# A change to a kernel

A Trainium2 kernel in raw Bass. Each change is traced through the code before it is run; then its result is given, and at the end why.

## The inputs

From the reference program:

~~~python
kernel_name = 'mk_flamingo_gated_d1_seqx_r4_f7a218'
~~~

The reference program's inputs, by name, type and shape:

~~~text
x: float32 [16, 112, 256]
ctx_1024: float32 [16, 375, 256]
mask_BxS2_bk0: bool [16, 375]
g_xattn: float32 [1]
g_ffn: float32 [1]
L0_xattn_ln_x_w: float32 [256]
L0_xattn_ln_x_b: float32 [256]
L0_xattn_ln_l_w: float32 [256]
L0_xattn_ln_l_b: float32 [256]
L0_xattn_Wq: float32 [256, 512]
L0_xattn_Wkv: float32 [256, 1024]
L0_xattn_q_scale: float32 [64]
L0_xattn_k_scale: float32 [64]
L0_xattn_Wo: float32 [512, 256]
L0_xattn_ln_o_w: float32 [256]
L0_xattn_ln_o_b: float32 [256]
L0_ffn_Wg: float32 [256, 8]
L0_ffn_W1: float32 [8, 256, 1024]
L0_ffn_b1: float32 [8, 1024]
L0_ffn_W2: float32 [8, 1024, 256]
L0_ffn_b2: float32 [8, 256]
~~~

## The kernel

This version passes the check below. Parts that the changes do not touch are left out, as marked.

~~~python
from contextlib import ExitStack
import concourse.bass as bass
from concourse import mybir
ALU = mybir.AluOpType
ACT = mybir.ActivationFunctionType
AX = mybir.AxisListType
F32 = mybir.dt.float32
F32R = mybir.dt.float32r
BF16 = mybir.dt.bfloat16
F16 = mybir.dt.float16
I32 = mybir.dt.int32
U32 = mybir.dt.uint32
U8 = mybir.dt.uint8
P = 128
LN_EPS = 1e-5
# ... lines 16 to 21 left out
class Slot:
    def __init__(self, half, par, batches, steady=False):
        self.half, self.par, self.steady = half, par, steady
        self.s = s = 2 * half + par
        self.norm = steady or 0 <= s + 2 < batches
        self.project = steady or 0 <= s + 1 < batches
        self.heads = steady or 0 <= s < batches
        self.tail = steady or 0 <= s - 1 < batches
        self.gate = steady or 0 <= s - 2 < batches
    def at(self, k):
        return self.s + k, (self.par + k) % 2, self.half + (self.par + k) // 2
# ... lines 33 to 35 left out
):
    B, S, D = x.shape
    M = ctx_1024.shape[1]
    DH = q_scale.shape[0]
    INNER = Wq.shape[1]
    H = INNER // DH
    E, _, FF = W1.shape
    KD = D // P
    KI = INNER // P
    KF = FF // P
    R = 3
    CP = M // R
    KEYS = M + S
    KT = 4
    KR = (KEYS + KT - 1) // KT
    KP = KR * KT
    TOK = B * S
    CAP = TOK * 2 // E
    ST = CAP // S
# ... lines 55 to 57 left out
    assert CP * R == M and ST * S == CAP and B * E == P and KEYS < 512
# ... lines 59 to 80 stand in the diff
        eng.wait_ge(sem, count)
    def run_slots(eng, do):
        for slot in FIRST:
# ... lines 84 to 87 left out
        for slot in LAST:
            do(slot)
    with ExitStack() as stack:
        def sb(name, shape, dt=F32):
            return stack.enter_context(nc.sbuf_tensor(name, shape, dt))
        def ps(name, shape, dt=F32):
            return stack.enter_context(nc.psum_tensor(name, shape, dt))
        def sem(name):
            return stack.enter_context(nc.semaphore(name))
        diff = sb("diff", [P, P], I32)
        same = sb("same", [P, P], I32)
        ident = sb("ident", [P, P])
        ident_b = sb("ident_b", [P, P], BF16)
# ... lines 101 to 104 left out
        minus_half = sb("minus_half", [P, 8])
        raw1 = sb("raw1", [P, KD * FF])
        raw2 = sb("raw2", [P, KF * D])
        wg = sb("wg", [P, KD, E])
# ... lines 109 to 111 left out
        qk_scale = sb("qk_scale", [P, 1])
        b1_rows = sb("b1_rows", [E * KF, P])
        b1T = sb("b1T", [P, E * KF])
        b2_all = sb("b2_all", [S, E, D])
        logits = sb("logits", [S, B * E])
        x1 = sb("x1", [S, 2, D])
        x2 = sb("x2", [S, 2, D])
# ... lines 119 to 146 left out
        xT = sb("xT", [P, 2, KD, KP], F32R)
# ... lines 148 to 152 left out
        kn = sb("kn", [P, 2, INNER])
        qn = sb("qn", [S, INNER])
        kT = sb("kT", [P, 2, 2, KI, KP], F32R)
        qT = sb("qT", [P, 2, 2, KI, S], F32R)
# ... lines 157 to 160 left out
        prob = sb("prob", [S, 2, KP])
# ... lines 162 to 164 left out
        on = sb("on", [S, INNER])
        oT = sb("oT", [P, 2, KI, S], F32R)
        stat_o = sb("stat_o", [S, 6])
        mv_o = sb("mv_o", [S, 2])
        ve_o = sb("ve_o", [S, 1])
        rstd_o = sb("rstd_o", [S, 1])
# ... lines 171 to 175 left out
        x2T = sb("x2T", [P, KD, S])
        stack.close()
        stack = persistent
        tied = sb("tied", [S, B * E])
        score = sb("score", [P, S])
# ... lines 181 to 197 left out
        eq_b = sb("eq_b", [P, S], BF16)
# ... lines 199 to 201 left out
        chosen = sb("chosen", [P, S], BF16)
        chosen_count = sb("chosen_count", [P, 1])
        before_c = sb("before_c", [P, P], BF16)
        eqT = sb("eqT", [S, P], BF16)
        chosenT = sb("chosenT", [S, P], BF16)
# ... lines 207 to 215 left out
        ex = sb("ex", [S, 2, ST, D])
        exT = sb("exT", [P, 2, KD, CAP], F32R)
        w1 = sb("w1", [P, 2, 2, KD, FF], F32R)
        w2 = sb("w2", [P, 2, 2, KF, D], F32R)
        hid = sb("hid", [P, 2, CAP])
        hidT = sb("hidT", [P, 2, KF, CAP], F32R)
# ... lines 222 to 233 stand in the diff
        qk_in = sem("qk_in")
# ... lines 235 to 244 left out
        def settle(eng):
            eng.sem_inc(waited, 1)
# ... lines 247 to 251 left out
        xn_done, z0_done = sem("xn_done"), sem("z0_done")
# ... lines 253 to 259 stand in the diff
        v_full, v_free = sem("v_full"), sem("v_free")
        nm_done = sem("nm_done")
        s_full, neg_done, exp_done = sem("s_full"), sem("neg_done"), sem("exp_done")
        p_full, p_free = sem("p_full"), sem("p_free")
        pv_done = sem("pv_done")
        rden_done, on_done = sem("rden_done"), sem("on_done")
        wo_full, wo_stat, wo_mv, wo_eps, wo_rstd, wo_free = (
# ... lines 267 to 269 left out
        t_high = sem("t_high")
        w_high, w_low = sem("w_high"), sem("w_low")
        v_step = sem("v_step")
        score_full = sem("score_full")
        counted, totalled = sem("counted"), sem("totalled")
        eqT_full, eqT_copied, prefix_full = sem("eqT_full"), sem("eqT_copied"), sem("prefix_full")
        chosen_full, chosenT_copied, place_full = sem("chosen_full"), sem("chosenT_copied"), sem("place_full")
        tied_done, eq_done, chosen_done = sem("tied_done"), sem("eq_done"), sem("chosen_done")
        sig_done = sem("sig_done")
        b1_full, b1_done = sem("b1_full"), sem("b1_done")
        hot_done, id_full, idx_done = sem("hot_done"), sem("id_full"), sem("idx_done")
        ext_full, ext_free = sem("ext_full"), sem("ext_free")
        ext_high = sem("ext_high")
# ... lines 283 to 289 left out
        block = stack.enter_context(nc.Block())
# ... lines 291 to 296 stand in the diff
            return mm
# ... lines 298 to 365 left out
        def _(pool):
# ... lines 367 to 373 left out
            def do(slot):
# ... lines 375 to 389 left out
                def rnorms(m):
# ... lines 391 to 396 left out
                    nc.gpsimd.tensor_tensor(rnorm[0:rows, m, :], ss_max[0:rows, m, :], minus_half[0:rows, 0:H], ALU.pow).then_inc(rn_done, 1)
# ... lines 398 to 409 stand in the diff
                    settle(pool)
                    nc.gpsimd.tensor_scalar(var_eps2[0:S, :], mean_var2[0:S, 1:2], LN_EPS, None, ALU.add).then_inc(eps2_done, 1)
                    wait_for(pool, eps2_done, b + 1)
                    nc.gpsimd.tensor_tensor(rstd2[0:S, :], var_eps2[0:S, :], minus_half[0:S, 0:1], ALU.pow).then_inc(rstd2_done, 1)
# ... lines 414 to 426 stand in the diff
                    nc.gpsimd.tensor_tensor(z[0:S, R, :], z0[0:S, R, :], lat_w[0:S, 0, :], ALU.mult).then_inc(zl_mul, 1)
                    wait_for(pool, zl_mul, b + 1)
                    nc.gpsimd.tensor_tensor(z[0:S, R, :], z[0:S, R, :], lat_w[0:S, 1, :], ALU.add).then_inc(zl_done, 1)
# ... lines 430 to 462 left out
            def lows(e, par):
                wait_for(pool, w1_high, e + 1)
                nc.gpsimd.tensor_tensor(w1[:, par, 1, :, :].rearrange("p k n -> p (k n)"), raw1[:, :],
                                        w1[:, par, 0, :, :].rearrange("p k n -> p (k n)").bitcast(F32),
                                        ALU.subtract).then_inc(w1_low, 1)
                wait_for(pool, w2_high, e + 1)
# ... lines 469 to 475 stand in the diff
            gather(0, 0, 0)
            for par in range(2):
                pool.wait_ge(x1_out[par], 16 * (B // 2 + 1))
# ... lines 479 to 492 left out
        def _(act):
            act.wait_ge(wkv_in, 16)
            nc.scalar.activation(wkv[:, 0, :, :], wkv_raw, ACT.Copy).then_inc(w_high, 1)
            act.wait_ge(wq_in, 16)
            nc.scalar.activation(wq[:, 0, :, :], wq_raw, ACT.Copy).then_inc(w_high, 1)
            def small_products():
                act.wait_ge(small_in, 16 * N_SMALL)
# ... lines 500 to 511 stand in the diff
                wait_for(act, k_full, 5 * b + m + 1)
                wait_for(act, ss_done, 5 * b + (m - 1 if m else 0))
                nc.scalar.activation(sq[0:rows, m % 2, :], bankK[0:rows, 0:INNER], ACT.Square).then_inc(sq_done, 1)
                wait_for(act, kn_done, 5 * b + (m - 2 if m < 2 else m - 1 if m < KT else 0))
                nc.scalar.activation(kraw[0:rows, m % 2 if m < KT else 2, :], bankK[0:rows, 0:INNER], ACT.Copy).then_inc(k_free, 1)
            def empty_v(slot, t):
                b, par, _ = slot.at(1)
                wait_for(act, v_full, KT * b + t + 1)
# ... lines 520 to 527 stand in the diff
                wait_for(act, p_full, H * b + h - 1)
                if h == 0:
                    wait_for(act, rden_done, b - 1)
                nc.scalar.activation(prob[:, h % 2, :], negs[:, h % 2, :], ACT.Exp, bias=least[:, h:h + 1],
                                     scale=-1.0, accum_out=den[:, par, h:h + 1]).then_inc(exp_done, 1)
            def empty_p(n, h):
# ... lines 534 to 574 stand in the diff
                    if h > 0 and slot.heads:
# ... lines 576 to 590 stand in the diff
                        if h == 6:
                            empty_v(slot, 2)
# ... lines 593 to 599 stand in the diff
                wait_for(act, h_full, KF * (e - 1))
                nc.scalar.activation(w1[:, par, 0, :, :].rearrange("p k n -> p (k n)"), raw1[:, :], ACT.Copy).then_inc(w1_high, 1)
                wait_for(act, w2_in, 16 * (e + 1))
                wait_for(act, y_full, 2 * (e - 1))
                nc.scalar.activation(w2[:, par, 0, :, :].rearrange("p k n -> p (k n)"), raw2[:, :], ACT.Copy).then_inc(w2_high, 1)
# ... lines 605 to 611 stand in the diff
                    wait_for(act, hid_done, KF * e + f - 1)
                    nc.scalar.activation(hid[:, f % 2, :], bankS[:, f % 2, 0:CAP], ACT.Gelu,
                                         bias=b1T[:, bass.ds(e * KF + f, 1)]).then_inc(h_free, 1)
            highs(0, 0)
            act.wait_ge(b1_done, 1)
# ... lines 617 to 627 left out
        def _(dve):
# ... lines 629 to 638 left out
            def link(ins):
                n_steps[0] += 1
                ins.then_inc(v_step, 1)
                dve.wait_ge(v_step, n_steps[0])
# ... lines 643 to 686 left out
            def sum_squares(slot, m):
# ... lines 688 to 691 left out
                nc.vector.tensor_reduce(ss[0:rows, m, :], sq[0:rows, m % 2, :].rearrange("p (h d) -> p h d", h=H),
                                        AX.X, ALU.add).then_inc(ss_done, 1)
            def unit(slot, m):
# ... lines 695 to 697 left out
                src = kraw[0:rows, m % 2 if m < KT else 2, :].rearrange("p (h d) -> p h d", h=H)
# ... lines 699 to 705 stand in the diff
                wait_for(dve, k_free, 5 * b + m + 1)
                nc.vector.tensor_tensor(dst.rearrange("p (h d) -> p h d", h=H), src, scale, ALU.mult).then_inc(kn_done, 1)
# ... lines 708 to 733 left out
            def out_stats(slot):
                b, _, _ = slot.at(-1)
                wait_for(dve, wo_full, b + 1)
                nc.vector.bn_stats(stat_o[:, :], bankV[0:S, 0:D]).then_inc(wo_stat, 1)
                wait_for(dve, wo_stat, b + 1)
                settle(dve)
                nc.vector.bn_aggr(mv_o[:, :], stat_o[:, :]).then_inc(wo_mv, 1)
            def out_norm(slot):
                b, _, _ = slot.at(-1)
                wait_for(dve, wo_rstd, b + 1)
                wait_for(dve, yw_done, b)
                nc.vector.tensor_scalar(y_o[:, :], bankV[0:S, 0:D], mv_o[:, 0:1], rstd_o[:, :],
                                        ALU.subtract, ALU.mult).then_inc(wo_free, 1)
# ... lines 747 to 753 left out
            def gate_norm(slot):
                b, par, n = slot.at(-2)
                wait_for(dve, g_rstd, b + 1)
# ... lines 757 to 791 stand in the diff
            def small_products():
                dve.wait_ge(tanh_done, 1)
                dve.wait_ge(small_in, 16 * N_SMALL)
                nc.vector.tensor_scalar(o_w[:, :, :], o_w[:, :, :], tanhs[:, 0:1], None, ALU.mult).then_inc(const_done, 1)
                dve.wait_ge(w_high, 3)
                nc.vector.tensor_tensor(wo[:, 1, :, :], wo_raw, wo[:, 0, :, :].bitcast(F32), ALU.subtract).then_inc(w_low, 1)
            def do(slot):
# ... lines 799 to 803 left out
                for h in range(H):
# ... lines 805 to 820 left out
                    if h == 2:
                        if slot.tail:
                            divide(slot)
                        if slot.project:
                            unit(slot, 0)
# ... lines 826 to 834 stand in the diff
                        if slot.project:
                            unit(slot, 2)
                            sum_squares(slot, 4)
                            low_k(slot, 1)
# ... lines 839 to 847 stand in the diff
                    if h == 6:
# ... lines 849 to 866 stand in the diff
            nc.vector.tensor_scalar(half_i[:, 0, :], key[:, :], 16, None, ALU.arith_shift_right)
            link(nc.vector.tensor_scalar(half_i[:, 1, :], key[:, :], 0xFFFF, None, ALU.bitwise_and))
# ... lines 869 to 902 left out
            with nc.allow_low_precision(reason="counts up to 112 are exact"):
                nc.vector.tensor_scalar(eq_b[:, :], lo_f[:, :], bound[:, :], None, ALU.is_equal, ALU.add,
                                        accum_out=eq_count[:, :]).then_inc(eq_done, 1)
# ... lines 906 to 912 stand in the diff
            link(nc.vector.tensor_scalar(first_eq[:, :], bankS[:, 0, 0:S], earlier[:, :], need[:, :], ALU.add, ALU.is_le))
            link(nc.vector.tensor_tensor(first_eq[:, :], first_eq[:, :], eq_b[:, :], ALU.mult))
            link(nc.vector.tensor_tensor(first_eq[:, :], first_eq[:, :], gt_b[:, :], ALU.add))
            link(nc.vector.tensor_scalar(chosen[:, :], first_eq[:, :], 1.0, None, ALU.mult, ALU.add,
# ... lines 917 to 923 stand in the diff
            dve.wait_ge(sig_done, 1)
            link(nc.vector.tensor_copy(carry[:, :, 2], sig[:, :]))
            link(nc.vector.tensor_tensor(rest[:, :], sig[:, :], carry[:, :, 2], ALU.subtract))
            link(nc.vector.tensor_copy(carry[:, :, 3], rest[:, :]))
# ... lines 928 to 934 stand in the diff
                    "s (b e) c -> s b (e c)", e=E)[:, :, bass.ds(e * 5, 5)]).then_inc(carry_done, 1)
# ... lines 936 to 940 left out
# ... lines 941 to 947 stand in the diff
                    wait_for(dve, h_free, KF * e + f + 1)
                    wait_for(dve, y_full, 2 * e)
                    nc.vector.tensor_copy(hidT[:, 0, f, :], hid[:, f % 2, :]).then_inc(hid_high, 1)
                    wait_for(dve, hid_high, KF * e + f + 1)
# ... lines 952 to 1006 left out
# ... lines 1007 to 1024 stand in the diff
                    last = products(bankK[0:KR, 0:INNER], lambda a: xT[:, a, kc, t * KR:(t + 1) * KR],
                                    lambda a: wkv[:, a, kc, 0:INNER], kc == 0, kc == KD - 1)
                last.then_inc(k_full, 1)
            def queries(slot):
                b, _, _ = slot.at(1)
                wait_for(pe, w_low, 2)
                wait_for(pe, k_free, 5 * b + KT)
                for kc in range(KD):
                    last = products(bankK[0:S, 0:INNER], lambda a: xT[:, a, kc, M:KEYS], lambda a: wq[:, a, kc, :],
                                    kc == 0, kc == KD - 1)
# ... lines 1035 to 1041 stand in the diff
                for kc in range(KD):
                    last = products(bankV[0:KR, 0:INNER], lambda a: xT[:, a, kc, t * KR:(t + 1) * KR],
                                    lambda a: wkv[:, a, kc, INNER:], kc == 0, kc == KD - 1)
                last.then_inc(v_full, 1)
# ... lines 1046 to 1078 stand in the diff
                wait_for(pe, p_free, n)
                if h == 0:
                    wait_for(pe, on_done, b)
                    wait_for(pe, v_free, KT * (b + 1))
# ... lines 1083 to 1085 left out
                last.then_inc(pv_done, 1)
# ... lines 1087 to 1102 stand in the diff
                for c in range(KI):
                    last = products(bankV[0:S, 0:D], lambda a: oT[:, a, c, :], lambda a: wo[:, a, c, :],
                                    c == 0, c == KI - 1)
                last.then_inc(wo_full, 1)
# ... lines 1107 to 1143 stand in the diff
                            transpose_k(slot, 2)
# ... lines 1145 to 1158 left out
                    if slot.project:
# ... lines 1160 to 1175 stand in the diff
                            values(slot, 2)
                        if h == 7:
# ... lines 1178 to 1200 stand in the diff
                for b in range(B):
                    if b % HOT == 0:
                        wait_for(pe, hot_done, e * (B // HOT) + b // HOT + 1)
# ... lines 1204 to 1208 left out
            def transpose_ex(e, par, n):
                wait_for(pe, ex_in[par], 16 * ST * (n + 1))
# ... lines 1211 to 1217 stand in the diff
                wait_for(pe, w1_low, e + 1)
                wait_for(pe, ext_free, 2 * (e + 1))
                for f in range(KF):
                    wait_for(pe, h_free, KF * e + f - 1)
# ... lines 1222 to 1275 left out
~~~

## The check

Each version is built for the chip and then run in the instruction-level simulator with its race detector on. The run must end, and the outputs must be finite and agree with the reference within bounds. A version can fail by a data race, a semaphore race, a deadlock, NaN or inf, wrong values, a read of memory that it has not written, or a refusal by the build. The simulator fills memory that was never written with NaN and refuses most reads of bytes that still belong to an earlier tile.

## Change 1, to the kernel above

~~~diff
--- before.py
+++ after.py
@@ -59,22 +59,25 @@
     tokens = nc.dram_tensor("tokens_scratch", [TOK, D], F32).ap()
     out_rows = out.rearrange("b t d -> (b t) d")
     T_ORDER = ("xT0", "xT1", "x2T", "gate", "kT0", "oT", "kT1", "kT2", "kT3", "qT")
-    def t_present(slot):
-        return [n for n in T_ORDER if (slot.tail if n == "oT" else slot.gate if n in ("x2T", "gate") else slot.project)]
+    def t_bank_of(name):
+        return T_ORDER.index(name) % 2
+    def t_present(slot, bank):
+        return [n for n in T_ORDER[bank::2]
+                if (slot.tail if n == "oT" else slot.gate if n in ("x2T", "gate") else slot.project)]
     FIRST = [Slot(-1, 0, B), Slot(-1, 1, B), Slot(0, 0, B), Slot(0, 1, B)]
     LOOP = (1, B // 2 - 1)
     LAST = [Slot(B // 2 - 1, 0, B), Slot(B // 2 - 1, 1, B), Slot(B // 2, 0, B), Slot(B // 2, 1, B)]
-    START2 = sum(len(t_present(s)) for s in FIRST)
+    def t_before(slot, bank):
+        start = sum(len(t_present(s, bank)) for s in FIRST)
+        if slot.steady or 2 <= slot.s <= B - 1:
+            return start + (slot.s - 2) * (len(T_ORDER) // 2)
+        if slot.s < 2:
+            return sum(len(t_present(s, bank)) for s in FIRST if s.s < slot.s)
+        return start + sum(len(t_present(Slot(s // 2, s % 2, B), bank)) for s in range(2, slot.s))
     def t_number(slot, name):
-        names = t_present(slot)
-        if slot.steady or 2 <= slot.s <= B - 1:
-            before = START2 + (slot.s - 2) * len(T_ORDER)
-        elif slot.s < 2:
-            before = sum(len(t_present(s)) for s in FIRST if s.s < slot.s)
-        else:
-            before = START2 + sum(len(t_present(Slot(s // 2, s % 2, B))) for s in range(2, slot.s))
-        return before + names.index(name) + 1
-    T_ALL = t_number(LAST[-1], "gate")
+        bank = t_bank_of(name)
+        return t_before(slot, bank) + t_present(slot, bank).index(name) + 1
+    T_ALL = [t_before(Slot(B // 2 + 1, 0, B), bank) for bank in range(2)]
     def wait_for(eng, sem, count):
         if isinstance(count, int) and count <= 0:
             return
@@ -222,12 +225,13 @@
         y_b = sb("y_b", [S, ST, D])
         y = sb("y", [S, 2, ST, D])
         bankS = ps("bankS", [P, 2, 512])
-        bankP = ps("bankP", [P, 2, 512])
-        bankT = ps("bankT", [P, 512])
+        bankP = ps("bankP", [P, 512])
+        bankT = [ps("bankT0", [P, 512]), ps("bankT1", [P, 512])]
         bankK = ps("bankK", [P, 512])
         bankV = ps("bankV", [P, 512])
         bankO = ps("bankO", [P, 512])
         bankY = (bankK, bankV)
+        bankX = (bankP, bankT[0])
         raw_in = [sem("raw_in0"), sem("raw_in1")]
         res_in = [sem("res_in0"), sem("res_in1")]
         small_in = sem("small_in")
@@ -253,7 +257,7 @@
         stat2_done, mv2_done, rstd2_done, z0x_done = sem("stat2_done"), sem("mv2_done"), sem("rstd2_done"), sem("z0x_done")
         eps_done, eps2_done = sem("eps_done"), sem("eps2_done")
         zc_mul, zc_done, zl_mul, zl_done = sem("zc_mul"), sem("zc_done"), sem("zl_mul"), sem("zl_done")
-        t_full, t_free = sem("t_full"), sem("t_free")
+        t_full, t_free = [sem("t_full0"), sem("t_full1")], [sem("t_free0"), sem("t_free1")]
         k_full, k_free = sem("k_full"), sem("k_free")
         kn_done = sem("kn_done")
         sq_done, ss_done, max_done, rn_done = sem("sq_done"), sem("ss_done"), sem("max_done"), sem("rn_done")
@@ -291,6 +295,10 @@
         wkv_raw = raw1[:, :].rearrange("p (k n) -> p k n", k=KD)
         wq_raw = raw2[:, 0:KD * INNER].rearrange("p (k n) -> p k n", k=KD)
         wo_raw = raw2[:, KD * INNER:KD * INNER + KI * D].rearrange("p (k n) -> p k n", k=KI)
+        def pieces(n, width, flat=False):
+            if flat:
+                return lambda bank: bank[:, 0:n * width]
+            return lambda bank: bank[:, 0:n * width].rearrange("p (c k) -> p c k", c=n)
         def products(out, lhs, rhs, first, last):
             for n, (a, b) in enumerate(((0, 0), (0, 1), (1, 0))):
                 mm = nc.tensor.matmul(out, lhs(a), rhs(b), start=first and n == 0, stop=last and n == 2)
@@ -398,12 +406,20 @@
                 if slot.project:
                     for m in range(KT + 1):
                         rnorms(m)
+                if slot.tail:
+                    b, par, n = slot.at(-1)
+                    wait_for(pool, wo_mv, b + 1)
+                    settle(pool)
+                    nc.gpsimd.tensor_scalar(ve_o[:, :], mv_o[:, 1:2], LN_EPS, None, ALU.add).then_inc(wo_eps, 1)
+                    wait_for(pool, wo_eps, b + 1)
+                    nc.gpsimd.tensor_tensor(rstd_o[:, :], ve_o[:, :], minus_half[0:S, 0:1], ALU.pow).then_inc(wo_rstd, 1)
                 if slot.norm:
                     b, _, _ = slot.at(2)
                     wait_for(pool, rows_in, 16 * 4)
                     wait_for(pool, z0_done, b + 1)
                     if slot.project:
-                        wait_for(pool, t_full, t_number(slot, "xT1"))
+                        for kc in range(KD):
+                            wait_for(pool, t_full[t_bank_of(f"xT{kc}")], t_number(slot, f"xT{kc}"))
                     w_row = ctx_w[0:CP, 0:1, :].to_broadcast([CP, R, D])
                     nc.gpsimd.tensor_tensor(z[0:CP, 0:R, :], z0[0:CP, 0:R, :], w_row, ALU.mult).then_inc(zc_mul, 1)
                     wait_for(pool, mv2_done, b + 1)
@@ -414,13 +430,6 @@
                     wait_for(pool, zc_mul, b + 1)
                     b_row = ctx_w[0:CP, 1:2, :].to_broadcast([CP, R, D])
                     nc.gpsimd.tensor_tensor(z[0:CP, 0:R, :], z[0:CP, 0:R, :], b_row, ALU.add).then_inc(zc_done, 1)
-                if slot.tail:
-                    b, par, n = slot.at(-1)
-                    wait_for(pool, wo_mv, b + 1)
-                    settle(pool)
-                    nc.gpsimd.tensor_scalar(ve_o[:, :], mv_o[:, 1:2], LN_EPS, None, ALU.add).then_inc(wo_eps, 1)
-                    wait_for(pool, wo_eps, b + 1)
-                    nc.gpsimd.tensor_tensor(rstd_o[:, :], ve_o[:, :], minus_half[0:S, 0:1], ALU.pow).then_inc(wo_rstd, 1)
                 if slot.norm:
                     b, _, _ = slot.at(2)
                     wait_for(pool, z0x_done, b + 1)
@@ -469,7 +478,8 @@
                 nc.gpsimd.tensor_tensor(w2[:, par, 1, :, :].rearrange("p k n -> p (k n)"), raw2[:, :],
                                         w2[:, par, 0, :, :].rearrange("p k n -> p (k n)").bitcast(F32),
                                         ALU.subtract).then_inc(w2_low, 1)
-            pool.wait_ge(t_free, T_ALL)
+            for bank in range(2):
+                pool.wait_ge(t_free[bank], T_ALL[bank])
             lows(0, 0)
             for par in range(2):
                 pool.wait_ge(x2_out[par], 16 * (B // 2 + 1))
@@ -500,12 +510,14 @@
                 nc.scalar.activation(tanhs[:, :], gains[:, :], ACT.Tanh).then_inc(tanh_done, 1)
                 act.wait_ge(wo_in, 16)
                 nc.scalar.activation(wo[:, 0, :, :], wo_raw, ACT.Copy).then_inc(w_high, 1)
-            def empty_t(slot, name, dst, src):
-                wait_for(act, t_full, t_number(slot, name))
-                nc.scalar.activation(dst, src, ACT.Copy).then_inc(t_free, 1)
-            def high_t(slot, name, dst, src, **kw):
-                wait_for(act, t_full, t_number(slot, name))
-                nc.scalar.activation(dst, src, ACT.Copy, **kw).then_inc(t_high, 1)
+            def empty_t(slot, name, dst, cols):
+                bank = t_bank_of(name)
+                wait_for(act, t_full[bank], t_number(slot, name))
+                nc.scalar.activation(dst, cols(bankT[bank]), ACT.Copy).then_inc(t_free[bank], 1)
+            def high_t(slot, name, dst, cols, **kw):
+                bank = t_bank_of(name)
+                wait_for(act, t_full[bank], t_number(slot, name))
+                nc.scalar.activation(dst, cols(bankT[bank]), ACT.Copy, **kw).then_inc(t_high, 1)
             def take_k(slot, m):
                 b, _, _ = slot.at(1)
                 rows = KR if m < KT else S
@@ -520,8 +532,7 @@
                 nc.scalar.activation(V[0:KR, par, t, :], bankV[0:KR, 0:INNER], ACT.Copy).then_inc(v_free, 1)
             def empty_k(slot, t):
                 b, par, _ = slot.at(1)
-                src = bankT[:, 0:KI * KR].rearrange("p (c k) -> p c k", c=KI)
-                high_t(slot, f"kT{t}", kT[:, par, 0, :, t * KR:(t + 1) * KR], src)
+                high_t(slot, f"kT{t}", kT[:, par, 0, :, t * KR:(t + 1) * KR], pieces(KI, KR))
             def exp(slot, h):
                 b, par, _ = slot.at(0)
                 wait_for(act, neg_done, H * b + h + 1)
@@ -534,41 +545,39 @@
                 wait_for(act, p_full, n)
                 wait_for(act, pv_done, n - 2)
                 nc.scalar.activation(pT[0:KR, h % 2, :, :],
-                                     bankP[0:KR, h % 2, 0:KT * S].rearrange("p (t s) -> p t s", t=KT),
+                                     bankP[0:KR, 0:KT * S].rearrange("p (t s) -> p t s", t=KT),
                                      ACT.Copy).then_inc(p_free, 1)
             def do(slot):
                 if not slot.steady and slot.s == 0:
                     small_products()
                 for h in range(H):
-                    if slot.heads:
-                        exp(slot, h)
-                    if slot.project:
-                        if h == 0:
-                            high_t(slot, "xT0", xT[:, 0, 0, 0:KEYS], bankT[:, 0:KEYS])
-                        if h == 1:
-                            take_k(slot, 0)
+                    if h == 0 and slot.project:
+                        high_t(slot, "xT0", xT[:, 0, 0, 0:KEYS], pieces(1, KEYS, flat=True))
                     if h == 2 and slot.gate:
-                        empty_t(slot, "x2T", x2T[:, :, :], bankT[:, 0:KD * S].rearrange("p (k s) -> p k s", k=KD))
-                    if h == 2 and slot.project:
-                        take_k(slot, 2)
+                        empty_t(slot, "x2T", x2T[:, :, :], pieces(KD, S))
                     if h == 3 and slot.gate:
                         b, _, _ = slot.at(-2)
-                        empty_t(slot, "gate", logits[:, bass.ds(b * E, E)], bankT[0:S, 0:E])
+                        empty_t(slot, "gate", logits[:, bass.ds(b * E, E)], lambda bank: bank[0:S, 0:E])
                     if slot.project:
-                        if h == 3:
-                            empty_k(slot, 0)
-                        if h == 4:
-                            take_k(slot, 4)
                         if h == 5:
                             empty_k(slot, 2)
-                            empty_v(slot, 1)
                         if h == 6:
                             empty_k(slot, 3)
                         if h == 7:
                             b, par, _ = slot.at(1)
                             wait_for(act, qk_done, 1)
-                            high_t(slot, "qT", qT[:, par, 0, :, :],
-                                    bankT[:, 0:KI * S].rearrange("p (c s) -> p c s", c=KI), scale=qk_scale[:, 0:1])
+                            high_t(slot, "qT", qT[:, par, 0, :, :], pieces(KI, S), scale=qk_scale[:, 0:1])
+                    if slot.heads:
+                        exp(slot, h)
+                    if slot.project:
+                        if h == 2:
+                            take_k(slot, 2)
+                        if h == 3:
+                            take_k(slot, 3)
+                        if h == 4:
+                            take_k(slot, 4)
+                        if h == 5:
+                            empty_v(slot, 1)
                     b, _, _ = slot.at(0)
                     if h == 0 and slot.tail:
                         empty_p(H * b, H - 1)
@@ -576,15 +585,16 @@
                         empty_p(H * b + h, h - 1)
                     if slot.project:
                         if h == 0:
-                            high_t(slot, "xT1", xT[:, 0, 1, 0:KEYS], bankT[:, 0:KEYS])
+                            high_t(slot, "xT1", xT[:, 0, 1, 0:KEYS], pieces(1, KEYS, flat=True))
                         if h == 1:
+                            take_k(slot, 0)
                             take_k(slot, 1)
                         if h == 2:
                             empty_v(slot, 0)
                         if h == 3:
-                            take_k(slot, 3)
+                            empty_k(slot, 0)
                     if h == 3 and slot.tail:
-                        high_t(slot, "oT", oT[:, 0, :, :], bankT[:, 0:KI * S].rearrange("p (c s) -> p c s", c=KI))
+                        high_t(slot, "oT", oT[:, 0, :, :], pieces(KI, S))
                     if slot.project:
                         if h == 4:
                             empty_k(slot, 1)
@@ -593,7 +603,8 @@
                         if h == 7:
                             empty_v(slot, 3)
             run_slots(act, do)
-            act.wait_ge(t_free, T_ALL)
+            for bank in range(2):
+                act.wait_ge(t_free[bank], T_ALL[bank])
             nc.scalar.activation(sig[:, :], logits[:, :], ACT.Sigmoid).then_inc(sig_done, 1)
             def highs(e, par):
                 wait_for(act, w1_in, 16 * (e + 1))
@@ -605,7 +616,7 @@
             def high_ex(e):
                 for kc in range(KD):
                     wait_for(act, ext_full, 2 * e + kc + 1)
-                    nc.scalar.activation(exT[:, 0, kc, :], bankP[:, kc, 0:CAP], ACT.Copy).then_inc(ext_high, 1)
+                    nc.scalar.activation(exT[:, 0, kc, :], bankX[kc][:, 0:CAP], ACT.Copy).then_inc(ext_high, 1)
             def hidden(e):
                 for f in range(KF):
                     wait_for(act, h_full, KF * e + f + 1)
@@ -699,7 +710,7 @@
                 scale = rnorm[0:rows, m, :].unsqueeze(2).to_broadcast([rows, H, DH])
                 if m < KT:
                     if m >= 2:
-                        wait_for(dve, t_full, t_number(slot, f"kT{m - 2}"))
+                        wait_for(dve, t_full[t_bank_of(f"kT{m - 2}")], t_number(slot, f"kT{m - 2}"))
                     dst = kn[0:rows, m % 2, :]
                 else:
                     dst = qn[:, :]
@@ -757,35 +768,32 @@
                 wait_for(dve, x2_out[par], 16 * (n + 1))
                 nc.vector.tensor_scalar(x2[:, par, :], x1[:, par, :], mv_g[:, 0:1], rstd_g[:, :],
                                         ALU.subtract, ALU.mult).then_inc(x2_done, 1)
-            def low_t(slot, name, dst, src, high, n, scale=None):
-                wait_for(dve, t_high, n)
+            def low_t(slot, name, dst, cols, high, scale=None):
+                bank = t_bank_of(name)
+                wait_for(dve, t_high, high_number(slot, name))
                 if scale is None:
-                    nc.vector.tensor_tensor(dst, src, high.bitcast(F32), ALU.subtract).then_inc(t_free, 1)
+                    nc.vector.tensor_tensor(dst, cols(bankT[bank]), high.bitcast(F32), ALU.subtract).then_inc(t_free[bank], 1)
                 else:
-                    nc.vector.scalar_tensor_tensor(out=dst, in0=src, scalar=scale, in1=high.bitcast(F32),
-                                                   op0=ALU.mult, op1=ALU.subtract).then_inc(t_free, 1)
+                    nc.vector.scalar_tensor_tensor(out=dst, in0=cols(bankT[bank]), scalar=scale, in1=high.bitcast(F32),
+                                                   op0=ALU.mult, op1=ALU.subtract).then_inc(t_free[bank], 1)
             def high_number(slot, name):
-                names = [n for n in t_present(slot) if n not in ("x2T", "gate")]
+                names = [n for n in T_ORDER if n not in ("x2T", "gate") and n in t_present(slot, t_bank_of(n))]
                 if slot.steady or 1 <= slot.s <= B - 1:
                     before = 14 + (slot.s - 1) * 8
                 else:
                     before = 7 * (slot.s + 1) if slot.s < 1 else 14 + (B - 2) * 8 + (slot.s - B + 1)
                 return before + names.index(name) + 1
             def low_x(slot, kc):
-                low_t(slot, f"xT{kc}", xT[:, 1, kc, 0:KEYS], bankT[:, 0:KEYS], xT[:, 0, kc, 0:KEYS],
-                      high_number(slot, f"xT{kc}"))
+                low_t(slot, f"xT{kc}", xT[:, 1, kc, 0:KEYS], pieces(1, KEYS, flat=True), xT[:, 0, kc, 0:KEYS])
             def low_k(slot, t):
                 b, par, _ = slot.at(1)
                 cols = slice(t * KR, (t + 1) * KR)
-                low_t(slot, f"kT{t}", kT[:, par, 1, :, cols], bankT[:, 0:KI * KR].rearrange("p (c k) -> p c k", c=KI),
-                      kT[:, par, 0, :, cols], high_number(slot, f"kT{t}"))
+                low_t(slot, f"kT{t}", kT[:, par, 1, :, cols], pieces(KI, KR), kT[:, par, 0, :, cols])
             def low_q(slot):
                 b, par, _ = slot.at(1)
-                low_t(slot, "qT", qT[:, par, 1, :, :], bankT[:, 0:KI * S].rearrange("p (c s) -> p c s", c=KI),
-                      qT[:, par, 0, :, :], high_number(slot, "qT"), scale=qk_scale[:, 0:1])
+                low_t(slot, "qT", qT[:, par, 1, :, :], pieces(KI, S), qT[:, par, 0, :, :], scale=qk_scale[:, 0:1])
             def low_o(slot):
-                low_t(slot, "oT", oT[:, 1, :, :], bankT[:, 0:KI * S].rearrange("p (c s) -> p c s", c=KI),
-                      oT[:, 0, :, :], high_number(slot, "oT"))
+                low_t(slot, "oT", oT[:, 1, :, :], pieces(KI, S), oT[:, 0, :, :])
             for n, (parts, raw) in enumerate(((wkv, wkv_raw), (wq, wq_raw))):
                 dve.wait_ge(w_high, n + 1)
                 nc.vector.tensor_tensor(parts[:, 1, :, :], raw, parts[:, 0, :, :].bitcast(F32), ALU.subtract).then_inc(w_low, 1)
@@ -826,9 +834,9 @@
                             sum_squares(slot, 2)
                     if h == 3:
                         if slot.project:
-                            low_k(slot, 0)
                             unit(slot, 1)
                             sum_squares(slot, 3)
+                            low_k(slot, 0)
                         if slot.tail:
                             low_o(slot)
                     if h == 4:
@@ -839,9 +847,14 @@
                         if slot.norm:
                             norm_rows(slot)
                     if h == 5:
+                        if slot.tail:
+                            out_stats(slot)
                         if slot.project:
                             low_k(slot, 2)
                             unit(slot, 3)
+                        if slot.tail:
+                            out_norm(slot)
+                        if slot.project:
                             mask_row(slot)
                         if slot.norm:
                             norm_again(slot)
@@ -849,18 +862,16 @@
                         if slot.project:
                             unit(slot, 4)
                             low_k(slot, 3)
-                        if slot.tail:
-                            out_stats(slot)
-                            out_norm(slot)
                         if slot.norm:
                             norm_end(slot)
                     if h == 7 and slot.project:
                         low_q(slot)
             run_slots(dve, do)
-            dve.wait_ge(t_free, T_ALL)
+            for bank in range(2):
+                dve.wait_ge(t_free[bank], T_ALL[bank])
             nc.vector.tensor_scalar(tied[:, :], logits[:, :], SIGMOID_ONE, 0.0, ALU.min, ALU.add).then_inc(tied_done, 1)
             dve.wait_ge(score_full, 1)
-            link(nc.vector.tensor_copy(score[:, :], bankT[:, 0:S]))
+            link(nc.vector.tensor_copy(score[:, :], bankT[1][:, 0:S]))
             bits = score[:, :].bitcast(I32)
             link(nc.vector.tensor_scalar(fold[:, :], bits, 31, 0x7FFFFFFF, ALU.arith_shift_right, ALU.bitwise_and))
             link(nc.vector.tensor_tensor(key[:, :], bits, fold[:, :], ALU.bitwise_xor))
@@ -906,7 +917,7 @@
                 nc.vector.tensor_scalar(gt_b[:, :], lo_f[:, :], bound[:, :], None, ALU.is_gt, ALU.add,
                                         accum_out=gt_count[:, :]).then_inc(eq_done, 1)
             dve.wait_ge(eqT_full, 1)
-            nc.vector.tensor_copy(eqT[:, :], bankP[0:S, 0, 0:P // 2].bitcast(BF16)).then_inc(eqT_copied, 1)
+            nc.vector.tensor_copy(eqT[:, :], bankP[0:S, 0:P // 2].bitcast(BF16)).then_inc(eqT_copied, 1)
             dve.wait_ge(prefix_full, 1)
             link(nc.vector.tensor_copy(earlier[:, :], bankO[:, 1:2]))
             link(nc.vector.tensor_scalar(need[:, :], bankO[:, 0:1], -1.0, float(CAP), ALU.mult, ALU.add))
@@ -917,7 +928,7 @@
                                          accum_out=chosen_count[:, :]))
             nc.vector.tensor_scalar(before_c[:, :], before_e[:, :], chosen_count[:, :], None, ALU.mult).then_inc(chosen_done, 1)
             dve.wait_ge(chosen_full, 1)
-            link(nc.vector.tensor_copy(chosenT[:, :], bankP[0:S, 0, 0:P // 2].bitcast(BF16)))
+            link(nc.vector.tensor_copy(chosenT[:, :], bankP[0:S, 0:P // 2].bitcast(BF16)))
             nc.vector.tensor_copy(first_eq[0:S, 0:1], chosenT[:, 0:1]).then_inc(chosenT_copied, 1)
             dve.wait_ge(place_full, 1)
             link(nc.vector.tensor_tensor(place[:, :], bankS[0:S, 0, 0:P], chosenT[:, :], ALU.mult))
@@ -928,7 +939,7 @@
             link(nc.vector.tensor_tensor(rest[:, :], rest[:, :], carry[:, :, 3], ALU.subtract))
             link(nc.vector.tensor_copy(carry[:, :, 4], rest[:, :]))
             dve.wait_ge(b1_full, 1)
-            nc.vector.tensor_copy(b1T[:, :], bankT[:, 0:E * KF]).then_inc(b1_done, 1)
+            nc.vector.tensor_copy(b1T[:, :], bankT[1][:, 0:E * KF]).then_inc(b1_done, 1)
             def hot(e, par):
                 wait_for(dve, id_full, e)
                 nc.vector.tensor_copy(carry_e[:, par, :, :], carry[:, :, :].rearrange(
@@ -941,7 +952,7 @@
             def lows_ex(e):
                 for kc in range(KD):
                     wait_for(dve, ext_high, 2 * e + kc + 1)
-                    nc.vector.tensor_tensor(exT[:, 1, kc, :], bankP[:, kc, 0:CAP], exT[:, 0, kc, :].bitcast(F32),
+                    nc.vector.tensor_tensor(exT[:, 1, kc, :], bankX[kc][:, 0:CAP], exT[:, 0, kc, :].bitcast(F32),
                                             ALU.subtract).then_inc(ext_free, 1)
             def split_hidden(e):
                 for f in range(KF):
@@ -1007,18 +1018,23 @@
         def _(pe):
             pe.wait_ge(const_done, 1)
             def t_bank(slot, name):
-                wait_for(pe, t_free, t_number(slot, name) - 1)
+                bank = t_bank_of(name)
+                wait_for(pe, t_free[bank], t_number(slot, name) - 1)
+                return bankT[bank], t_full[bank]
+            def t_taken(slot, name):
+                wait_for(pe, t_free[t_bank_of(name)], t_number(slot, name))
             def transpose_x(slot, kc):
                 b, _, _ = slot.at(1)
                 wait_for(pe, zc_done, b + 1)
                 wait_for(pe, zl_done, b + 1)
-                t_bank(slot, f"xT{kc}")
+                bank, full = t_bank(slot, f"xT{kc}")
                 for r in range(R):
-                    nc.tensor.transpose(bankT[:, r * CP:(r + 1) * CP], z[0:CP, r, kc * P:(kc + 1) * P], ident[0:CP, 0:CP])
-                nc.tensor.transpose(bankT[:, M:KEYS], z[0:S, R, kc * P:(kc + 1) * P], ident[0:S, 0:S]).then_inc(t_full, 1)
+                    nc.tensor.transpose(bank[:, r * CP:(r + 1) * CP], z[0:CP, r, kc * P:(kc + 1) * P], ident[0:CP, 0:CP])
+                nc.tensor.transpose(bank[:, M:KEYS], z[0:S, R, kc * P:(kc + 1) * P], ident[0:S, 0:S]).then_inc(full, 1)
             def keys(slot, t):
                 b, _, _ = slot.at(1)
-                wait_for(pe, t_free, t_number(slot, "xT1"))
+                for kc in range(KD):
+                    t_taken(slot, f"xT{kc}")
                 wait_for(pe, w_low, 1)
                 wait_for(pe, k_free, 5 * b + t)
                 for kc in range(KD):
@@ -1035,7 +1051,7 @@
                 last.then_inc(k_full, 1)
             def values(slot, t):
                 b, _, _ = slot.at(1)
-                if t != 2 or not slot.tail:
+                if t != 1 or not slot.tail:
                     wait_for(pe, v_free, KT * b + t)
                 else:
                     wait_for(pe, wo_free, b - 1)
@@ -1046,33 +1062,32 @@
             def transpose_k(slot, t):
                 b, _, _ = slot.at(1)
                 wait_for(pe, kn_done, 5 * b + t + 1)
-                t_bank(slot, f"kT{t}")
+                bank, full = t_bank(slot, f"kT{t}")
                 for c in range(KI):
-                    last = nc.tensor.transpose(bankT[:, c * KR:(c + 1) * KR], kn[0:KR, t % 2, c * P:(c + 1) * P],
+                    last = nc.tensor.transpose(bank[:, c * KR:(c + 1) * KR], kn[0:KR, t % 2, c * P:(c + 1) * P],
                                                ident[0:KR, 0:KR])
-                last.then_inc(t_full, 1)
+                last.then_inc(full, 1)
             def transpose_q(slot):
                 b, _, _ = slot.at(1)
                 wait_for(pe, kn_done, 5 * b + KT + 1)
-                t_bank(slot, "qT")
+                bank, full = t_bank(slot, "qT")
                 for c in range(KI):
-                    last = nc.tensor.transpose(bankT[:, c * S:(c + 1) * S], qn[:, c * P:(c + 1) * P], ident[0:S, 0:S])
-                last.then_inc(t_full, 1)
+                    last = nc.tensor.transpose(bank[:, c * S:(c + 1) * S], qn[:, c * P:(c + 1) * P], ident[0:S, 0:S])
+                last.then_inc(full, 1)
             def scores(slot, h):
                 b, par, _ = slot.at(0)
                 if h == 0:
-                    wait_for(pe, t_free, t_number(slot, "xT0") - 1 if slot.project else t_before(slot))
+                    for bank in range(2):
+                        wait_for(pe, t_free[bank], t_before(slot, bank))
                 wait_for(pe, neg_done, H * b + h - 1)
                 r = DH * (h % 2)
                 products(bankS[0:S, h % 2, 0:KP], lambda a: qT[r:r + DH, par, a, h // 2, :],
                          lambda a: kT[r:r + DH, par, a, h // 2, :], True, True).then_inc(s_full, 1)
-            def t_before(slot):
-                return t_number(slot, t_present(slot)[0]) - 1
             def transpose_p(n, h):
                 wait_for(pe, exp_done, n)
-                wait_for(pe, p_free, n - 2)
+                wait_for(pe, p_free, n - 1)
                 for t in range(KT):
-                    last = nc.tensor.transpose(bankP[0:KR, h % 2, t * S:(t + 1) * S], prob[:, h % 2, t * KR:(t + 1) * KR],
+                    last = nc.tensor.transpose(bankP[0:KR, t * S:(t + 1) * S], prob[:, h % 2, t * KR:(t + 1) * KR],
                                                ident[0:S, 0:S])
                 last.then_inc(p_full, 1)
             def attend(n, b, par, h):
@@ -1087,16 +1102,16 @@
             def transpose_o(slot):
                 b, _, _ = slot.at(-1)
                 wait_for(pe, on_done, b + 1)
-                t_bank(slot, "oT")
+                bank, full = t_bank(slot, "oT")
                 for c in range(KI):
-                    last = nc.tensor.transpose(bankT[:, c * S:(c + 1) * S], on[:, c * P:(c + 1) * P], ident[0:S, 0:S])
-                last.then_inc(t_full, 1)
+                    last = nc.tensor.transpose(bank[:, c * S:(c + 1) * S], on[:, c * P:(c + 1) * P], ident[0:S, 0:S])
+                last.then_inc(full, 1)
             def project_out(slot):
                 b, _, _ = slot.at(-1)
                 wait_for(pe, w_low, 3)
-                wait_for(pe, t_free, t_number(slot, "oT"))
+                t_taken(slot, "oT")
                 if slot.project:
-                    wait_for(pe, v_free, KT * (b + 2) + 2)
+                    wait_for(pe, v_free, KT * (b + 2) + 1)
                 else:
                     wait_for(pe, v_free, KT * B)
                     wait_for(pe, wo_free, b)
@@ -1107,37 +1122,33 @@
             def transpose_x2(slot):
                 b, par, _ = slot.at(-2)
                 wait_for(pe, x2_done, b + 1)
-                t_bank(slot, "x2T")
+                bank, full = t_bank(slot, "x2T")
                 for kc in range(KD):
-                    last = nc.tensor.transpose(bankT[:, kc * S:(kc + 1) * S], x2[:, par, kc * P:(kc + 1) * P], ident[0:S, 0:S])
-                last.then_inc(t_full, 1)
+                    last = nc.tensor.transpose(bank[:, kc * S:(kc + 1) * S], x2[:, par, kc * P:(kc + 1) * P], ident[0:S, 0:S])
+                last.then_inc(full, 1)
             def gate_logits(slot):
                 wait_for(pe, small_in, 16 * N_SMALL)
-                wait_for(pe, t_free, t_number(slot, "x2T"))
-                t_bank(slot, "gate")
+                t_taken(slot, "x2T")
+                bank, full = t_bank(slot, "gate")
                 for kc in range(KD):
-                    last = nc.tensor.matmul(bankT[0:S, 0:E], x2T[:, kc, :], wg[:, kc, :], start=(kc == 0), stop=(kc == KD - 1))
-                last.then_inc(t_full, 1)
+                    last = nc.tensor.matmul(bank[0:S, 0:E], x2T[:, kc, :], wg[:, kc, :], start=(kc == 0), stop=(kc == KD - 1))
+                last.then_inc(full, 1)
             def do(slot):
                 for h in range(H):
                     b, par, _ = slot.at(0)
                     if slot.heads:
                         scores(slot, h)
-                    if slot.project:
-                        if h == 0:
-                            transpose_x(slot, 0)
-                        if h == 1:
-                            keys(slot, 0)
-                    if h == 2:
-                        if slot.gate:
-                            transpose_x2(slot)
-                        if slot.project:
-                            keys(slot, 2)
+                    if slot.project and h == 0:
+                        transpose_x(slot, 0)
+                    if h == 2 and slot.gate:
+                        transpose_x2(slot)
                     if h == 3 and slot.gate:
                         gate_logits(slot)
                     if slot.project:
+                        if h == 2:
+                            keys(slot, 2)
                         if h == 3:
-                            transpose_k(slot, 0)
+                            keys(slot, 3)
                         if h == 4:
                             queries(slot)
                         if h == 5:
@@ -1160,16 +1171,17 @@
                         if h == 0:
                             transpose_x(slot, 1)
                         if h == 1:
+                            keys(slot, 0)
                             keys(slot, 1)
                         if h == 2:
                             values(slot, 0)
                         if h == 3:
-                            keys(slot, 3)
+                            transpose_k(slot, 0)
                     if h == 3 and slot.tail:
                         transpose_o(slot)
                     if slot.project and h == 4:
                         transpose_k(slot, 1)
-                    if h == 5 and slot.tail:
+                    if h == 4 and slot.tail:
                         project_out(slot)
                     if slot.project:
                         if h == 6:
@@ -1178,23 +1190,23 @@
                             values(slot, 3)
             run_slots(pe, do)
             pe.wait_ge(tied_done, 1)
-            nc.tensor.transpose(bankT[:, 0:S], tied[:, :], ident[0:S, 0:S]).then_inc(score_full, 1)
+            nc.tensor.transpose(bankT[1][:, 0:S], tied[:, :], ident[0:S, 0:S]).then_inc(score_full, 1)
             with pe.Fori(0, BITS) as i:
                 pe.wait_ge(counted, i + 1)
                 nc.tensor.matmul(bankO[:, 0:TRIES], same_e[:, :], count[:, :], start=True, stop=True).then_inc(totalled, 1)
             pe.wait_ge(eq_done, 1)
-            nc.tensor.transpose(bankP[0:S, 0, 0:P // 2].bitcast(BF16), eq_b[:, :], ident_b[:, :]).then_inc(eqT_full, 1)
+            nc.tensor.transpose(bankP[0:S, 0:P // 2].bitcast(BF16), eq_b[:, :], ident_b[:, :]).then_inc(eqT_full, 1)
             pe.wait_ge(eq_done, 2)
             nc.tensor.matmul(bankO[:, 0:1], same_e[:, :], gt_count[:, :], start=True, stop=True)
             nc.tensor.matmul(bankO[:, 1:2], before_e[:, :], eq_count[:, :], start=True, stop=True)
             pe.wait_ge(eqT_copied, 1)
             nc.tensor.matmul(bankS[:, 0, 0:S], eqT[:, :], upto[0:S, 0:S], start=True, stop=True).then_inc(prefix_full, 1)
             pe.wait_ge(chosen_done, 1)
-            nc.tensor.transpose(bankP[0:S, 0, 0:P // 2].bitcast(BF16), chosen[:, :], ident_b[:, :]).then_inc(chosen_full, 1)
+            nc.tensor.transpose(bankP[0:S, 0:P // 2].bitcast(BF16), chosen[:, :], ident_b[:, :]).then_inc(chosen_full, 1)
             pe.wait_ge(chosenT_copied, 1)
             nc.tensor.matmul(bankS[0:S, 0, 0:P], upto[0:S, 0:S], chosenT[:, :], start=True, stop=False)
             nc.tensor.matmul(bankS[0:S, 0, 0:P], ones_b[:, :], before_c[:, :], start=False, stop=True).then_inc(place_full, 1)
-            nc.tensor.transpose(bankT[:, 0:E * KF], b1_rows[:, :], ident[0:E * KF, 0:E * KF]).then_inc(b1_full, 1)
+            nc.tensor.transpose(bankT[1][:, 0:E * KF], b1_rows[:, :], ident[0:E * KF, 0:E * KF]).then_inc(b1_full, 1)
             def find(e, par):
                 wait_for(pe, carry_done, e + 1)
                 wait_for(pe, gate_sum, 2 * e)
@@ -1211,7 +1223,7 @@
                 wait_for(pe, ext_free, 2 * e)
                 for kc in range(KD):
                     for t in range(ST):
-                        last = nc.tensor.transpose(bankP[:, kc, t * S:(t + 1) * S], ex[:, par, t, kc * P:(kc + 1) * P],
+                        last = nc.tensor.transpose(bankX[kc][:, t * S:(t + 1) * S], ex[:, par, t, kc * P:(kc + 1) * P],
                                                    ident[0:S, 0:S])
                     last.then_inc(ext_full, 1)
             def expert_in(e, par, n):
~~~

### Trace

1. Hunks in order, no judgement.
- Header: `t_present`, `t_before`, `t_number` and `T_ALL` are counted per bank, with bank = index in `T_ORDER` mod 2.
- PSUM: `bankP` goes from two banks to one, `bankT` becomes two tensors, and `bankX` is new.
- Semaphores: `t_full` and `t_free` become pairs. `pieces` is new.
- Pool: the `wo_eps`/`wo_rstd` block moves ahead of the norm block; z waits on both xT fills; the end waits on both banks.
- ACT: `empty_t`/`high_t` pick the bank; transpose copies go ahead of `exp`; `take_k(0)`, `take_k(3)` and `empty_k(0)` move; `high_ex` uses `bankX`.
- DVE: `unit` waits per bank; `low_t` takes a column function; `low_k(0)` moves behind `sum_squares(3)`; out_stats/out_norm move to h 5; the late phase uses `bankT[1]` and a 2-D `bankP`.
- PE: `t_bank` returns a bank and a semaphore; `transpose_p` waits `n - 1`; `values` tests t = 1; `project_out` moves to h 4 and waits `+ 1`; keys(0), keys(3) and transpose_k(0) move.

2. Does PSUM still fit? bankS 2 + bankP 1 + bankT 2 + K, V, O 3 = 8 banks of 2 KiB, the full set and no more. Two semaphores are added, and the Trainium skill's overview gives 256.

3. Bank orders. Bank 0 holds xT0, x2T, kT0, kT1, kT3; bank 1 holds xT1, gate, oT, kT2, qT. PE issues xT0 (h0), xT1 (h0 late), x2T (h2), gate (h3), kT0 and oT (h3 late), kT1 (h4 late), kT2 (h5), with kT3 and qT in partly hidden lines for h6 and h7. Each bank sees its own list in order.

4. Counts by hand. Slot -2 has no transposes. Slots -1 and 0 have project only: bank 0 gets xT0, kT0, kT1, kT3 = 4, and bank 1 gets xT1, kT2, qT = 3. Slot 1 adds oT: 4 and 4. So `start` is 12 and 10. Slots 2..B-2 have all ten, 5 per bank, matching `(slot.s - 2) * (len(T_ORDER) // 2)`; at slot B-1 the formula still counts only full slots before it. Slots B-1 and B hold x2T, gate, oT (1 and 2 each); slot B+1 holds x2T and gate. `T_ALL` uses s = B+2, so its sum covers 2..B+1. The totals agree.

5. Can different increments meet a `t_free` wait? Bank 0 gets its increments from DVE (xT0), ACT (x2T), then DVE. Filling number n waits `t_number - 1`, and ACT or DVE increments only after that fill, so increment n cannot precede n-1. Each bank is a strict chain. `t_high` is raised by ACT alone in the order xT0, xT1, kT0, oT, kT1, kT2, kT3, qT: ACT's h3 late block runs `empty_k(0)`, then oT. `high_number` lists them in `T_ORDER` order, with 7, 7, then 8 per slot, so it agrees.

6. Could PE overwrite a bank while ACT still reads it? `low_t` waits `t_high` and only then increments `t_free`, so both readers are finished at refill. Reads of one bank by ACT and DVE are ordered the same way.

7. Single `bankP`. `transpose_p(n)` now waits `p_free` n-1, so the previous copy-out is complete. Does this hang? For Hb+1 (PE h1) it needs p_free Hb, from ACT's `empty_p(H * b, H - 1)` at h0; for Hb+2 it needs `empty_p` of head 0 in ACT h1, now ahead of `take_k(0)`. That `empty_p` needs only `p_full` and `pv_done` n-2. The exact place of `attend` is left out; its waits shown are `p_free` n, on_done and v_free, which do not wait on a later copy.

8. keys(0) moved behind the hidden middle of PE h1. Suspicion: the middle waits for DVE's h2 `divide`, while DVE waits for `sum_squares(0)`. DVE's unchanged h2 branch starts at `sum_squares(slot, 2)`, so m = 0 and 1 come earlier, and m = 1 already needed keys(1), which stood behind the same middle. If that middle needed `divide`, the unchanged DVE order would be stuck on m = 1 already. keys(0) directly before keys(1) adds no edge of that kind. `take_k(0)` frees bankK for keys(1) through `k_free` 5b+1, and ACT runs it before `take_k(1)`.

9. h3: keys(3) waits `k_free` 5b+3, from `take_k(2)` at ACT h2, which needs kn_done 5b+1 (`unit(0)`, DVE h2). `take_k(3)` needs kn_done 5b+2, and DVE h3 now runs `unit(1)` first. `sum_squares(3)` then gets its sq, and `low_k(0)` waits kT0's high, issued by ACT after `take_k(3)`. With the old DVE order `low_k(0)` would have waited behind that; the new order agrees with ACT and PE.

10. ACT copies ahead of `exp`. x2T at h2 needs PE's transpose, x2_done and bank 0 freed of xT0. `gate_norm` appears in none of the visible h2..h7 blocks, so it belongs to earlier hidden lines; no printed wait there needs exp(2). kT2 at h5 needs `unit(2)` (DVE h4) and oT freed (DVE h3). kT3 needs `unit(3)` (h5) and kT1 freed (h4). qT needs `unit(4)` (h6) and kT2 freed (h5). xT0 at h0 needs zc_done and zl_done of the previous Pool slot. None needs the exp now behind it.

11. bankV. At slot 1 the tail batch is 0 and the project batch is 2. `project_out` waits v_free 4·2+1 = 9: values(0) is emptied. values(1) then waits `wo_free` b-1 = 1, which is `out_norm` of batch 0. values(2) waits v_free 10. The PE h5 call of values(1) is hidden, but `values` carries its own wait. Last slots: `KT * B` and `wo_free` b remain.

12. Can values(1) stall PE for ever? It waits DVE h5: out_stats (wo_full from PE h4), low_k(2) (ACT's kT2, PE's transpose_k(2) visible at the start of h5), unit(3) (kT1 filled at PE h4), then out_norm on `wo_rstd`. Pool reaches that after rnorms(4), fed by `sum_squares(4)` at DVE h4, and the wo_mv wait. Pool's block precedes `z0_done`, and out_norm precedes `norm_again`. Left in its old Pool place it could have waited for `norm_again`; that is why it moved. No cycle. `rstd_o` and `mv_o` reuse follows wo_full of the next batch, itself behind v_free or wo_free.

13. z overwrite: Pool now waits both `t_full` banks, so both transpose sets are done. keys waits `t_taken` for xT0 and xT1. scores(0) waits `t_before` on both banks, covering kT3 and qT with all earlier ones.

14. kn and WAR: `unit(2)` waits kT0 on bank 0, `unit(3)` kT1 on bank 0; m = 0, 1 follow the earlier low_k(2), low_k(3). xT rewrite follows `t_full`, and the PSUM notes of the Trainium skill say matmuls complete in program order, so values(3) has read.

15. Late phase. score in `bankT[1]` follows tied_done, itself behind both `T_ALL`. b1 follows chosenT_copied, far behind the score copy. transpose_ex in `bankP`/`bankT[0]` follows those and `ext_free` 2e. Pool's `lows(0, 0)` waits both banks. Hidden lines using the old bank names cannot be checked.

16. Weighing: counts, banks and reordered waits all close. The riskiest access is values(1) into bankV after the early `project_out`, closed by `wait_for(pe, wo_free, b - 1)`. The next is `bankP`, closed by `p_free, n - 1`. The remaining risk lies in hidden placements. The forecast is a pass.

Verdict before the run: it passes the check (chance of passing: 86 in 100).

### Result

The version passed the check.

## Why change 1 passed

A near version deadlocked:

~~~text
DeadlockException: Deadlock detected!
simulate(): machine quiescent with 20 timeline(s) still parked — deadlock:
  Core 0: DVE waits for ACT, ACT waits for DVE.
  The program has branches, so an instruction said to be still to come may never run.
  Core 0: DVE is stuck at I-1977 (TensorTensor, kernel.py:775): t_high (Sem178) is 2 and must be >= 3. ACT I-883 (Activation, kernel.py:520) would add 1, but comes 1 instruction after I-88
~~~

From that version to this one:

~~~diff
--- before.py
+++ after.py
@@ -835,7 +835,7 @@
                     if h == 3:
                         if slot.project:
-                            low_k(slot, 0)
                             unit(slot, 1)
                             sum_squares(slot, 3)
+                            low_k(slot, 0)
                         if slot.tail:
                             low_o(slot)
~~~

The tightest place is h 3, where ACT and DVE need each other's results in turn. ACT issues `take_k(slot, 3)` and, later in its queue, `empty_k(slot, 0)`. The Copy in `take_k(3)` waits `kn_done` for 5b + m - 1 = 5b + 2, so `unit(slot, 0)` and `unit(slot, 1)` must both be done. On DVE, `low_k(slot, 0)` waits `t_high`, which only `empty_k(0)` raises for kT0. DVE must therefore issue `unit(slot, 1)` before `low_k(slot, 0)`, as this version does. `unit(1)` needs `k_free` 5b + 2, from `take_k(1)` at ACT h 1.

The near version put `low_k(0)` first. Its message has DVE at `t_high` 2, needing 3. In the first projecting slot (s = -1, b = 0), `high_number` gives xT0 = 1, xT1 = 2, kT0 = 3, which matches. The ACT activation that would add 1 comes one instruction after the one where ACT is stuck. That one is likely the Copy of `take_k(3)`, waiting for `kn_done` 2 with `unit(1)` still behind `low_k(0)`; the message is cut before naming it. The deciding rule comes from the code's waits and the Trainium skill's PSUM page, which calls the ScalarE and VectorE queues strict FIFO.

On a chip. No chip run of this version is shown, and a pass in the simulator leaves that open.

The trace in hindsight. The forecast was right. Step 9 decided it: it computed `kn_done` 5b + 2, set `unit(1)` ahead of `low_k(0)`, and saw that the old DVE order would leave `low_k(0)` waiting behind `take_k(3)`. It did not carry that on to the closed cycle, which the near run shows. No conclusion is false here. Step 8 words one point loosely: the printed DVE h 2 branch runs `divide` and `unit(slot, 0)` first, and `sum_squares(slot, 2)` is only its first sum of squares.

Step 8 argued around PE's left-out middle of h 1. Step 7 rested on the unseen place of `attend`, step 11 on the hidden call of `values(1)`. In step 12 the reason given for Pool's move ("that is why it moved") was a guess, not run. The pass settles the doubts of steps 7, 8 and 11 for the simulator only, as it does the left-out late-phase uses in step 15; it does not show what the old Pool place would have done.

To carry over. When take-out copies are moved on one in-order engine, check that each wait they now stand behind is met by work which the other engine issues before it waits for those copies or anything behind them. Here that means comparing the ACT and DVE orders within one h step, starting in the first projecting slot.
